# A change to a kernel

A Trainium2 kernel in Tile for eight cores. Each change is traced through the code before it is run; then its result is given, and at the end why.

## The inputs

From the reference program:

~~~python
kernel_name = 'mk_conv_seq_d2_conv_nchw256_7ca1c2'
~~~

The reference program's inputs, by name, type and shape, before any split over the cores:

~~~text
x: bfloat16 [4, 256, 64, 64]
L0_conv_w1: bfloat16 [16, 256]
L0_conv_b1: bfloat16 [16]
L1_conv_weights: bfloat16 [256, 256, 3, 3]
L1_conv_gamma: bfloat16 [256]
L1_conv_beta: bfloat16 [256]
~~~

## The kernel

This version passes the check below.

~~~python
import numpy as np
import ml_dtypes
from concourse import mybir
import concourse.bass as bass
from concourse.libnrt import PhysicalAddress, get_dma_mask_from_physical, logical_to_physical_core_id
BF = mybir.dt.bfloat16
F16 = mybir.dt.float16
F32 = mybir.dt.float32
I32 = mybir.dt.int32
A = mybir.ActivationFunctionType
OP = mybir.AluOpType
AX = mybir.AxisListType
ET = mybir.EngineType
G = [list(range(8))]
NB = 256
XW = 264
SH = 1024.0
RMAX = 240.0
JO = [0, 7, 1, 2, 3, 4, 5, 6]
def input_shard_spec():
    return {"x": (("core_a", "core_b"), None, None, None),
            "L1_conv_weights": (("core_a", "core_b", "hbm"), None, None, None)}
def _consts_16():
    c = np.zeros((128, 518), np.float32)
    for r in range(4):
        c[32 * r + 16, 516] = SH
        for k in range(16):
            c[k, 32 * r + k] = 1.0
            c[k, 128 + 32 * r + 16] = -1.0 / SH
            c[32 * r + k, 256 + 32 * r + 16] = -1.0 / SH
            c[k, 384 + 32 * r + k] = 1.0
            c[32 * r + k, 512 + r] = 1.0
            c[32 * r + k, 517] = 1.0
    return c.astype(np.float16)
def _consts_f():
    selneg = np.zeros((128, 128), np.float32)
    keepc = np.ones((128, 1), np.float32)
    for r in range(4):
        selneg[:, 32 * r + 16] = -1.0 / SH
        keepc[32 * r + 16] = 0.0
    own = np.zeros((128, 4), np.float32)
    for r in range(4):
        own[32 * r:32 * r + 16, r] = 1.0
    return np.concatenate([np.eye(128, dtype=np.float32), selneg, keepc, own], axis=1)
def _masks():
    m = np.zeros((8, 128, 2), np.float32)
    for p in range(8):
        m[p, :, 0] = p % 2
        m[p, :, 1] = 1 - p % 2
    return m
def kernel(tc, ins, outs):
    nc = tc.nc
    x, w1, b1 = ins["x"], ins["L0_conv_w1"], ins["L0_conv_b1"]
    wts, gam, bet = ins["L1_conv_weights"], ins["L1_conv_gamma"], ins["L1_conv_beta"]
    out = outs[0]
    cid = nc.inline_tensor(np.eye(128, dtype=np.float32).astype(ml_dtypes.bfloat16), name="cid")
    csel = nc.inline_tensor(_consts_16(), name="csel")
    cstf = nc.inline_tensor(_consts_f(), name="cstf")
    msk = nc.inline_tensor(_masks(), name="msk")
    pid = nc.partition_id()
    h = pid % 2
    with tc.sbuf_pool(name="main", bufs=1) as P:
        ATc = tc.sbuf_pool(name="att", bufs=1)
        AT = ATc.__enter__()
        Qc = tc.sbuf_pool(name="rot", bufs=2)
        Q = Qc.__enter__()
        w1t = AT.tile([16, 256], BF, name="w1t")
        b1t = AT.tile([16, 1], BF, name="b1t")
        identb = AT.tile([128, 128], BF, name="identb")
        cs16 = AT.tile([128, 518], F16, name="cs16")
        cf = AT.tile([128, 261], F32, name="cf")
        g4 = P.tile([128, 2, 4], BF, name="g4")
        mk = P.tile([128, 2], F32, name="mk")
        xb = AT.tile([128, 2, 4096], BF, name="xb")
        wb = AT.tile([32, 2304], BF, name="wb")
        nc.scalar.dma_start(out=identb[:], in_=cid[:, :])
        nc.scalar.dma_start(out=w1t[:], in_=w1[:, :])
        nc.scalar.dma_start(out=cs16[:], in_=csel[:, :])
        nc.scalar.dma_start(out=b1t[:], in_=b1[:].rearrange("(k o) -> k o", o=1))
        xf = x[0].rearrange("(a p) h w -> p a (h w)", p=128)
        def load_x(lo, n):
            off = (h * 2048 + lo) if lo < 2048 else (2048 - h * 2048 + (lo - 2048))
            nc.sync.dma_start(out=xb[:, :, lo:lo + n], in_=xf[:, :, bass.ds(off, n)])
        load_x(0, 512)
        load_x(512, 512)
        load_x(1024, 1024)
        load_x(2048, 1024)
        load_x(3072, 1024)
        nc.sync.dma_start(out=cf[:], in_=cstf[:, :])
        nc.sync.dma_start(out=wb[:], in_=wts.rearrange("o i a b -> o (i a b)"))
        ident = identb[:]
        repq, selj, seld, rep16 = cs16[:, 0:128], cs16[:, 128:256], cs16[:, 256:384], cs16[0:16, 384:512]
        blk, bcol, frow = cs16[:, 512:516], cs16[:, 516:517], cs16[:, 517:518]
        identf, selneg, keep = cf[:, 0:128], cf[:, 128:256], cf[:, 256:257]
        FQ = AT.tile([128, 512], F16, name="FQ")
        b1h = AT.tile([16, 1], F16, name="b1h")
        FS = AT.tile([128, 2, 512], F16, name="FS")
        FM = AT.tile([128, 2048], F16, name="FM")
        sq = AT.tile([128, 2, 512], BF, name="sq")
        xT = AT.tile([128, 32, XW], BF, name="xT")
        ws = AT.tile([128, 6, 3, 32], BF, name="ws")
        wu = AT.tile([128, 6, 32], BF, name="wu")
        Uo = AT.tile([128, 6, 4, 32], BF, name="Uo")
        Ur = AT.tile([128, 8, 24, 32], BF, name="Ur")
        U = P.tile([128, 6, 4, 256], BF, name="U")
        V = P.tile([128, 4, 2, 34, 32], BF, name="V")
        w1z = AT.tile([128, 2, 32], BF, name="w1z")
        bS = AT.tile([128, 1], F32, name="bS")
        rmx = AT.tile([128, 1], F32, name="rmx")
        rall = AT.tile([1, 1], F32, name="rall")
        apad = P.tile([128, 2, 34, 66], BF, name="apad")
        warm = AT.tile([128, 512], BF, name="warm")
        epst = P.tile([128, 1], F32, name="epst")
        tw = P.tile([128, 1], F32, name="tw")
        MS = tc.manual_schedule(engines={ET.PE, ET.Activation, ET.DVE})
        MS.__enter__()
        nc.vector.memset(warm[:], 0.0)
        nc.vector.memset(w1z[:], 0.0)
        nc.gpsimd.memset(xT[:, :, 256:257], 10.0)
        for c in range(2):
            nc.gpsimd.memset(apad[:, c, :, 0:1], 0.0)
            nc.gpsimd.memset(apad[:, c, :, 65:66], 0.0)
        nc.gpsimd.memset(epst[:], 1e-5)
        Sc = tc.psum_pool(name="psm", bufs=1)
        S = Sc.__enter__()
        with tc.psum_pool(name="ps0", bufs=1) as S0:
            nc.scalar.activation(tw[:], warm[:, 0:1], A.Exp)
            pf = [S.tile([128, 512], F32, name=f"pf{g}", tag=f"acc{g}") for g in range(2)]
            for i in range(7):
                pd = S0.tile([128, 512], F32, name="pd", tag="px", bufs=3)
                nc.tensor.matmul(pd[:], lhsT=warm[:, 0:128], rhs=warm[:], start=True, stop=True)
            pw = S0.tile([128, 512], F32, name="pw", tag="px", bufs=3)
            pwv = pw[:].bitcast(BF)[:, 0:32].rearrange("p (c k) -> p c k", c=2)
            for c in range(2):
                nc.tensor.transpose(pwv[:, c, :], w1t[:, c * 128:(c + 1) * 128], identb[0:16, 0:16])
            nc.vector.tensor_copy(w1z[:, :, 0:16], pwv)
            nc.vector.tensor_copy(b1h[:], b1t[:])
            def fmat(g):
                for c in range(2):
                    for r in range(4):
                        q = 4 * g + r
                        nc.tensor.matmul(pf[g][32 * r:32 * r + 32, :], lhsT=w1z[:, c, :], rhs=xb[:, c, q * 512:(q + 1) * 512],
                                         start=(c == 0), stop=(c == 1), tile_position=(0, 32 * r))
                nc.scalar.activation(FS[:, g, :], pf[g][:], A.Identity, bias=bS[:])
                nc.vector.tensor_tensor(sq[:, g, :], FS[:, g, :], FS[:, g, :], op=OP.mult)
            pxs = {}
            def evac(q):
                nc.vector.tensor_copy(xT[:, 4 * q:4 * q + 4, 0:256], pxs[q])
            def xtr(q, act):
                px = S0.tile([128, 512], F32, name="px", tag="px", bufs=3) if q < 4 else S.tile([128, 512], F32, name="pt", tag="pt", bufs=2)
                pxv = px[:].bitcast(BF).rearrange("p (i c) -> p i c", c=256)
                for i in range(4):
                    for c in range(2):
                        o = q * 512 + i * 128
                        nc.tensor.transpose(pxv[:, i, c * 128:(c + 1) * 128], xb[:, c, o:o + 128], ident)
                pxs[q] = pxv
                if q > 5:
                    return
                if act:
                    nc.scalar.copy(xT[:, 4 * q:4 * q + 4, 0:256], pxv)
                else:
                    nc.vector.tensor_copy(xT[:, 4 * q:4 * q + 4, 0:256], pxv)
            def late_loads():
                for t in range(2):
                    for k, src in enumerate((gam, bet)):
                        nc.sync.dma_start(out=g4[64 * t:64 * t + 64, k, :], in_=src[:].rearrange("(q p) -> p q", p=64), allow_slow_non_contiguous=True)
                nc.sync.dma_start(out=mk[:], in_=msk[bass.ds(pid, 1)].rearrange("a p f -> (a p) f"))
            xtr(0, True)
            pb = S0.tile([128, 512], F32, name="pb", tag="px", bufs=3)
            nc.tensor.matmul(pb[:, 0:1], lhsT=rep16, rhs=b1h[:], start=True, stop=True)
            nc.vector.tensor_tensor(bS[:], pb[:, 0:1], bcol, op=OP.add)
            xtr(1, False)
            fmat(0)
            xtr(2, True)
            xtr(3, False)
            pm = S0.tile([128, 512], F32, name="pm", tag="pm")
            nc.tensor.matmul(pm[:], lhsT=repq, rhs=FS[:, 0, :], start=True, stop=False)
            nc.tensor.matmul(pm[:], lhsT=selj, rhs=sq[:, 0, :], start=False, stop=True)
            nc.scalar.copy(FM[:, 0:512], pm[:])
            pq = S.tile([128, 512], F32, name="pt", tag="pt", bufs=2)
            nc.tensor.matmul(pq[:], lhsT=seld, rhs=sq[:, 0, :], start=True, stop=True)
            nc.vector.scalar_tensor_tensor(FQ[:], FS[:, 0, :], frow, pq[:], op0=OP.mult, op1=OP.add)
            for q in (3, 1, 2):
                for r in range(4):
                    nc.sync.dma_start(out=FM[32 * r:32 * r + 17, q * 512:(q + 1) * 512], in_=FQ[32 * q:32 * q + 17, :])
            late_loads()
            xtr(4, True)
            fmat(1)
            xtr(5, False)
            rp = S.tile([128, 512], F32, name="rp", tag="acc0")
            def rmm(g):
                for i in range(4):
                    nc.tensor.matmul(rp[:, (4 * g + i) * 4:(4 * g + i + 1) * 4], lhsT=sq[:, g, i * 128:(i + 1) * 128], rhs=blk, start=True, stop=True)
            rmm(0)
        x1 = P.tile([128, 2, 2048], BF, name="x1")
        x1g = P.tile([128, 4, 2, 512], BF, name="x1g")
        x1b = P.tile([128, 4, 2, 512], F32, name="x1b")
        xsy = P.tile([128, 4], F32, name="xsy")
        st = P.tile([128, 4, 8], F32, name="st")
        bnd = P.tile([128, 2, 64], BF, name="bnd")
        hal = P.tile([128, 8, 128], BF, name="hal")
        al = P.tile([32, 1], F32, name="al")
        alg = P.tile([32, 8, 1], F32, name="alg")
        al4 = P.tile([128, 4], F32, name="al4")
        na2 = P.tile([128, 4], F32, name="na2")
        ag = P.tile([128, 4], F32, name="ag")
        bt = P.tile([128, 4], F32, name="bt")
        NG = 32
        if True:
            SEc = tc.psum_pool(name="pse", bufs=1)
            SE = SEc.__enter__()
            accs = {}
            dls = {}
            def energy_mm(g, e, p):
                j, gg = JO[g // 4], g % 4
                for s in range(2):
                    for r in range(4):
                        nc.tensor.matmul(e[:, r, s * 256:(s + 1) * 256], lhsT=FS[32 * r:32 * r + 17, s, gg * 128:(gg + 1) * 128],
                                         rhs=FM[32 * r:32 * r + 17, j * NB:(j + 1) * NB], start=True, stop=True, tile_position=(32 * r, 0))
                nc.scalar.activation(p[:], e[:], A.Exp)
            def energy(g):
                e = SE.tile([128, 4, 512], F32, name="e", tag="e")
                p = Q.tile([128, 4, 512], BF, name="p", tag="p")
                energy_mm(g, e, p)
                last["e"] = e
                return p
            last = {}
            def av(g, p, t):
                ji, gg = g // 4, g % 4
                if gg == 0 and t == 0:
                    accs[ji] = [S.tile([128, 512], F32, name=f"acc{u}", tag=f"acc{u}") for u in range(2)]
                    dls[ji] = Q.tile([128, 2, 256], BF, name="dl", tag="dl")
                n = 0
                for s in range(2):
                    for r in range(4):
                        nc.tensor.matmul(accs[ji][t][:, 0:257], lhsT=p[:, r, s * 256 + t * 128:s * 256 + (t + 1) * 128],
                                         rhs=xT[:, s * 16 + 4 * r + gg, 0:257], start=(gg == 0 and n == 0), stop=(gg == 3 and n == 7))
                        n += 1
                if gg == 3:
                    rr = Q.tile([128, 1], F32, name="rr", tag="rr")
                    nc.vector.reciprocal(rr[:], accs[ji][t][:, 256:257])
                    nc.vector.tensor_scalar(dls[ji][:, t, :], accs[ji][t][:, 0:256], rr[:], None, op0=OP.mult)
            def winograd_in(rows, eng):
                ev0, od0 = apad[:, :, rows, 0:64:2], apad[:, :, rows, 1:65:2]
                ev1, od1 = apad[:, :, rows, 2:66:2], apad[:, :, rows, 3:66:2]
                eng.tensor_tensor(V[:, 0, :, rows, :], ev0, ev1, op=OP.subtract)
                eng.tensor_tensor(V[:, 1, :, rows, :], od0, ev1, op=OP.add)
                eng.tensor_tensor(V[:, 2, :, rows, :], ev1, od0, op=OP.subtract)
                eng.tensor_tensor(V[:, 3, :, rows, :], od0, od1, op=OP.subtract)
            def post(ji):
                j = JO[ji]
                pt = S.tile([128, 512], F32, name="pt", tag="pt", bufs=2)
                pv = pt[:].bitcast(BF)[:, 0:512].rearrange("p (c n) -> p c n", c=2)
                for t in range(2):
                    for c in range(2):
                        nc.tensor.transpose(pv[:, c, t * 128:(t + 1) * 128], dls[ji][:, t, c * 128:(c + 1) * 128], ident)
                xs = x1[:, :, j * NB:(j + 1) * NB]
                nc.vector.tensor_tensor(xs, pv, xb[:, :, j * NB:(j + 1) * NB], op=OP.add)
                for c in range(2):
                    nc.scalar.activation(apad[:, c, 1 + 4 * j:5 + 4 * j, 1:65], x1[:, c, j * NB:(j + 1) * NB].rearrange("p (a b) -> p a b", b=64), A.Sign)
                winograd_in(slice(1 + 4 * j, 5 + 4 * j), nc.vector)
                t, o = (j // 2) % 2, (j % 2) * 256
                for hh in range(2):
                    nc.sync.dma_start(out=x1g[64 * t:64 * t + 64, hh:4:2, j // 4, o:o + 256], in_=x1[64 * hh:64 * hh + 64, :, j * NB:(j + 1) * NB])
                if ji == 1:
                    nc.gpsimd.tensor_copy(bnd[:], apad[:, :, bass.ds(32 - 31 * h, 1), 1:65].rearrange("p c a f -> p c (a f)"))
                    with tc.collective(replica_groups=G, shared_outs=[hal[:]], sems=32) as cc:
                        inc = cc.remote_dma_broadcast_einops(hal[:], bnd[:].rearrange("p a b -> p (a b)"), remote_sem=cc.sems[0], repeat="R p f -> S p R f")
                        cc.wait_inc(cc.sems[0], inc, acquire=[hal[:]])
                    hv = hal[:, bass.ds((pid // 2) * 2 + 1 - h, 1), :].rearrange("p a (c f) -> p (a c) f", c=2)
                    nc.gpsimd.tensor_scalar(apad[:, :, 0, 1:65], hv, mk[:, 0:1], None, op0=OP.mult)
                    nc.gpsimd.tensor_scalar(apad[:, :, 33, 1:65], hv, mk[:, 1:2], None, op0=OP.mult)
                    winograd_in(slice(0, 1), nc.gpsimd)
                    winograd_in(slice(33, 34), nc.gpsimd)
            def wown():
                pt = S.tile([128, 512], F32, name="pt", tag="acc1")
                pv = pt[:].bitcast(BF)[:, 0:576].rearrange("p (k o) -> p k o", o=32)
                for k in range(18):
                    src = wb[:, (k // 9) * 1152:(k // 9 + 1) * 1152].rearrange("p (c t) -> p c t", t=9)[:, :, k % 9]
                    nc.tensor.transpose(pv[:, k, :], src, identb[0:32, 0:32])
                nc.scalar.activation(ws[:].rearrange("p a t o -> p (a t) o"), pv, A.Sign)
            if True:
                prev = energy(0)
                xtr(6, False)
                rmm(1)
                nc.vector.tensor_reduce(rmx[:], rp[:, 0:32], axis=AX.X, op=OP.max)
                evac(6)
                nc.tensor.transpose(rp[0:1, 128:256], rmx[:], identf)
                nc.vector.tensor_reduce(rall[:], rp[0:1, 128:256], axis=AX.X, op=OP.max)
                xtr(7, False)
                evac(7)
                wown()
                rv = nc.values_load(rall[0:1, 0:1].bitcast(I32), skip_runtime_bounds_check_because="compare only")
                with tc.If(rv > int(np.float32(RMAX).view(np.int32)), preferred_fallthrough_block=False):
                    e0 = last["e"]
                    with tc.For_i(0, 16) as t:
                        mx = Q.tile([128, 8], F32, name="mx")
                        fz = Q.tile([128, 4, 128], F16, name="fz")
                        cols = bass.ds(t * 128, 128)
                        for b in range(8):
                            g, r = b // 4, b % 4
                            if g == 0:
                                nc.vector.tensor_scalar(fz[:, r, :], FM[:, cols], cf[:, 257 + r:258 + r], None, op0=OP.mult)
                            nc.tensor.matmul(e0[:, r, :], lhsT=fz[:, r, :], rhs=FS[:, g, :], start=True, stop=True)
                            nc.vector.tensor_reduce(mx[:, b:b + 1], e0[:, r, :], axis=AX.X, op=OP.max)
                        m1 = Q.tile([128, 1], F32, name="m1")
                        nc.vector.tensor_reduce(m1[:], mx[:], axis=AX.X, op=OP.max)
                        mr = Q.tile([128, 128], F32, name="mr")
                        nc.vector.tensor_scalar(mr[:], selneg, m1[:], None, op0=OP.mult)
                        nc.tensor.matmul(e0[:, 0, 0:128], lhsT=mr[:], rhs=identf, start=True, stop=True)
                        nc.vector.scalar_tensor_tensor(FM[:, cols], FM[:, cols], keep, e0[:, 0, 0:128], op0=OP.mult, op1=OP.add)
                    energy_mm(0, e0, prev)
                def alpha():
                    nc.vector.tensor_reduce(al[:], wb[:], axis=AX.X, op=OP.add, apply_absolute_value=True)
                    with tc.collective(replica_groups=G, shared_outs=[alg[:]], sems=2, stream="alpha") as cc:
                        inc = cc.remote_dma_broadcast_einops(alg[:], al[:], remote_sem=cc.sems[0], repeat="R p f -> S p R f")
                        cc.wait_inc(cc.sems[0], inc, acquire=[alg[:]])
                    for t in range(2):
                        for hh in range(2):
                            nc.sync.dma_start(out=al4[64 * t + 32 * hh:64 * t + 32 * hh + 32, :], in_=alg[:, hh:8:2, 0], allow_slow_non_contiguous=True)
                def alpha2():
                    nc.vector.tensor_scalar(al4[:], al4[:], 0.5 / 2304.0, None, op0=OP.mult)
                    nc.vector.tensor_tensor(ag[:], al4[:], g4[:, 0, :], op=OP.mult)
                    nc.vector.tensor_tensor(na2[:], al4[:], al4[:], op=OP.mult)
                    nc.vector.tensor_copy(bt[:], g4[:, 1, :])
                def winograd_w():
                    nc.gpsimd.tensor_tensor(wu[:], ws[:, :, 0, :], ws[:, :, 2, :], op=OP.add)
                    nc.gpsimd.tensor_tensor(Uo[:, :, 1, :], wu[:], ws[:, :, 1, :], op=OP.add)
                    nc.gpsimd.tensor_tensor(Uo[:, :, 2, :], wu[:], ws[:, :, 1, :], op=OP.subtract)
                    nc.gpsimd.tensor_tensor(Uo[:, :, 0, :], ws[:, :, 0, :], ws[:, :, 0, :], op=OP.add)
                    nc.gpsimd.tensor_tensor(Uo[:, :, 3, :], ws[:, :, 2, :], ws[:, :, 2, :], op=OP.add)
                    with tc.collective(replica_groups=G, shared_outs=[Ur[:]], sems=2, stream="wts") as cc:
                        inc = cc.remote_dma_broadcast_einops(Ur[:].rearrange("p r a o -> p r (a o)"), Uo[:].rearrange("p a j o -> p (a j o)"), remote_sem=cc.sems[0], repeat="R p f -> S p R f")
                        cc.wait_inc(cc.sems[0], inc, acquire=[Ur[:]])
                    Uv = U[:].rearrange("p a j (r o) -> p r (a j) o", r=8)
                    for r in range(8):
                        nc.gpsimd.tensor_copy(Uv[:, r], Ur[:, r])
                for g in range(1, NG + 1):
                    nxt = energy(g) if g < NG else None
                    if g == NG - 1:
                        nc.scalar.activation(tw[:], epst[:], A.Sqrt)
                    av(g - 1, prev, 0)
                    if (g - 1) % 4 == 0 and g > 1:
                        post((g - 1) // 4 - 1)
                    if g == 2:
                        alpha()
                    if g == 14:
                        alpha2()
                    if g == 29:
                        for q in range(4):
                            nc.gpsimd.tensor_scalar(x1b[:, q, 0, :], x1g[:, q, 0, :], bt[:, q:q + 1], None, op0=OP.add)
                    if g == 31:
                        nc.vector.tensor_copy(xsy[:], x1b[:, :, 0, 0])
                    if g == 1:
                        winograd_w()
                    av(g - 1, prev, 1)
                    prev = nxt
                SEc.__exit__(None, None, None)
                SBc = tc.psum_pool(name="psb", bufs=1)
                SB = SBc.__enter__()
                zt = P.tile([128, 4, 2, 512], F16, name="zt")
                junk = P.tile([128, 256], BF, name="junk")
                cur = {}
                def banks(s):
                    if s == 0:
                        return [SB.tile([128, 512], F32, name="m", tag=f"m{i}")[:, 0:256] for i in range(4)]
                    return [S.tile([128, 512], F32, name="m", tag=t, bufs=b)[:, 0:256] for t, b in (("acc0", 1), ("acc1", 1), ("pt", 2), ("pt", 2))]
                def comp(q, s, i):
                    if i == 0:
                        cur["m"] = banks(s)
                        cur["cc"] = P.tile([128, 2, 256], F16, name="cc", tag="cc", bufs=2)
                        cur["ab"] = P.tile([128, 2, 256], F16, name="ab", tag="ab", bufs=2)
                    mt, cc_, ab = cur["m"], cur["cc"], cur["ab"]
                    zv = zt[:, q, s, :].rearrange("p (n e) -> p e n", e=2)
                    n, j = 0, (1, 2, 0, 3)[i]
                    for c in range(2):
                        for dy in range(3):
                            for t in range(2):
                                r0 = 16 * s + 8 * t + dy
                                nc.tensor.matmul(mt[i][64 * t:64 * t + 64, :], lhsT=U[:, 3 * c + dy, j, q * 64:(q + 1) * 64],
                                                 rhs=V[:, j, c, r0:r0 + 8, :].rearrange("p a b -> p (a b)"), start=(n == 0), stop=(n == 5), tile_position=(0, 64 * t))
                            n += 1
                    if i < 2:
                        nc.scalar.copy(cc_[:, i, :], mt[i])
                    if i == 1:
                        nc.vector.tensor_tensor(ab[:, 0, :], cc_[:, 0, :], cc_[:, 1, :], op=OP.add)
                        nc.vector.tensor_tensor(ab[:, 1, :], cc_[:, 0, :], cc_[:, 1, :], op=OP.subtract)
                    if i >= 2:
                        e = i - 2
                        k = 2 * s + e
                        nc.vector.scalar_tensor_tensor(zv[:, e], ab[:, e, :], 1.0, mt[i], op0=OP.mult, op1=OP.add if e == 0 else OP.subtract,
                                                       accum_out=st[:, q, k:k + 1])
                        if k == 3:
                            nc.vector.scalar_tensor_tensor(junk[:], zv[:, e], 1.0 / 16384.0, zv[:, e], op0=OP.mult, op1=OP.mult, accum_out=st[:, q, 4 + k:5 + k])
                        else:
                            nc.scalar.activation(junk2[:], zv[:, e], A.Square, scale=1.0 / 128.0, accum_out=st[:, q, 4 + k:5 + k])
                    if (s, i) == (1, 1):
                        nc.scalar.activation(x1b[:, q, 1, :], x1g[:, q, 1, :], A.Identity, bias=bt[:, q:q + 1])
                fo = P.tile([128, 4, 2, 512], BF, name="fo")
                junk2 = P.tile([128, 256], BF, name="junk2")
                comp(0, 0, 0)
                post(7)
        Qc.__exit__(None, None, None)
        ATc.__exit__(None, None, None)
        with tc.sbuf_pool(name="tail", bufs=1) as TL:
            gat = TL.tile([128, 4, 7, 2, 512], BF, name="gat")
            ov = out[:].rearrange("b (q p) (e s t y) w -> q t p s b e (y w)", q=4, e=2, s=2, t=2)
            def conv(q, steps):
                for s in range(2):
                    for i in range(4):
                        if (q, s, i) != (0, 0, 0):
                            comp(q, s, i)
                        if steps and (s, i) in steps:
                            steps[(s, i)]()
                sg = P.tile([128, 2, 8, 8], F32, name=f"sg{q}")
                with tc.collective(replica_groups=G, shared_outs=[sg[:]], sems=1, stream=f"st{q}") as cc:
                    inc = cc.remote_dma_broadcast_einops(sg[:, 0], st[:, q, :], remote_sem=cc.sems[0], repeat="R p f -> S p R f")
                    for t in range(2):
                        inc += cc.remote_dma_broadcast_einops(sg[64 * t:64 * t + 64, 1], st[64 - 64 * t:128 - 64 * t, q, :], remote_sem=cc.sems[0], repeat="R p f -> S p R f")
                    cc.wait_inc(cc.sems[0], inc, acquire=[sg[:]])
                return finish_steps(q, sg)
            def finish_steps(q, sg):
                sm = P.tile([128, 2], F32, name=f"sm{q}")
                nm = P.tile([128, 1], F32, name=f"nm{q}")
                u = P.tile([128, 1], F32, name=f"u{q}")
                w = P.tile([128, 1], F32, name=f"w{q}")
                def fin(s):
                    nc.vector.scalar_tensor_tensor(fo[:, q, s, :], zt[:, q, s, :], u[:], x1b[:, q, s, :], op0=OP.mult, op1=OP.add)
                def norm():
                    nc.vector.tensor_reduce(sm[:], sg[:].rearrange("p a r (k e) -> p k (a r) e", k=2), axis=AX.XY, op=OP.add)
                    nc.vector.tensor_scalar(w[:], sm[:, 0:1], sm[:, 0:1], -1.0 / 16384.0 ** 2, op0=OP.mult, op1=OP.mult)
                    nc.vector.tensor_scalar(w[:], w[:], sm[:, 1:2], 0.0, op0=OP.add, op1=OP.max)
                    nc.scalar.activation(u[:], w[:], A.Sqrt, scale=na2[:, q:q + 1], bias=epst[:])
                    nc.vector.tensor_scalar(nm[:], sm[:, 0:1], -1.0 / 16384.0, None, op0=OP.mult)
                def affine():
                    zq = zt[:, q].rearrange("p s f -> p (s f)")
                    nc.vector.tensor_scalar(zq, zq, nm[:], None, op0=OP.add)
                    nc.vector.reciprocal(u[:], u[:])
                    nc.vector.tensor_tensor(u[:], u[:], ag[:, q:q + 1], op=OP.mult)
                    fin(0)
                    fin(1)
                    send(q)
                return {(0, 1): norm, (0, 3): affine}
            sends = []
            def send(q):
                with tc.collective(replica_groups=G, shared_outs=[gat[:, q]], sems=5, stream=f"send{q}") as cc:
                    sends.append(cc)
                    for arm in tc.SwitchCoreId([ET.Pool, ET.SP], n=256):
                        r = arm.logical % 8
                        dst = logical_to_physical_core_id(arm.logical - r, arm.node_id_4, trn_type="TRN2")
                        pa = PhysicalAddress.from_phys(dst, node_id=arm.node_id_4)
                        if r != 0:
                            mask = get_dma_mask_from_physical(arm.pa.phys, dst)
                            n = bin(mask).count("1")
                            for k in range(4):
                                s, ps = k // 2, slice(64 * (k % 2), 64 * (k % 2) + 64)
                                cc.remote_dma(gat[ps, q, r - 1, s], fo[ps, q, s], remote_sem=cc.sems[k], pid=pa.pnc, routing_id=pa.rid, dma_engine_mask=mask, local_sem=cc.sems[4])
                            for k in ((), (0,), (1,), (2, 3))[q]:
                                sends[k].wait_inc(sends[k].sems[4], 4 * n, acquire_for_writing=[fo[:, k]], block_collective=True)
                            continue
                        tot = sum(bin(get_dma_mask_from_physical(logical_to_physical_core_id(arm.logical + k, arm.node_id_4, trn_type="TRN2"), dst)).count("1") for k in range(1, 8))
                        for s in range(2) if q in (0, 3) else (slice(0, 2),):
                            for t in range(2):
                                nc.sync.dma_start(out=ov[q, t, :, s, 0, 0], in_=fo[64 * t:64 * t + 64, q, s])
                        cc.wait_entry_barrier(synchronizes=[gat[:, q]])
                        for k in range(4):
                            s, t = k // 2, k % 2
                            ps = slice(64 * t, 64 * t + 64)
                            cc.wait_inc(cc.sems[k], tot, acquire=[gat[ps, q, :, s]])
                            nc.sync.dma_start(out=ov[q, t, :, s, :, 1], in_=gat[ps, q, 0:7:2, s])
                            nc.sync.dma_start(out=ov[q, t, :, s, 1:4, 0], in_=gat[ps, q, 1:7:2, s])
            steps = None
            for q in range(4):
                steps = conv(q, steps)
            for k in ((0, 1), (0, 3)):
                steps[k]()
        SBc.__exit__(None, None, None)
        Sc.__exit__(None, None, None)
        MS.__exit__(None, None, None)
~~~

## The check

Each version is built for the chip and then run in the instruction-level simulator with its race detector on. The run must end, and the outputs must be finite and agree with the reference within bounds. A version can fail by a data race, a semaphore race, a deadlock, NaN or inf, wrong values, a read of memory that it has not written, or a refusal by the build. The simulator fills memory that was never written with NaN and refuses most reads of bytes that still belong to an earlier tile. Tile gives a tile its slot at its first write; tiles of one tag take their slots in the order in which the code first writes them, while other ready work may be reordered; a deadlock over slots is found when the kernel is built.

## Change 1, to the kernel above

~~~diff
--- before.py
+++ after.py
@@ -15,7 +15,7 @@
 NB = 256
 XW = 264
 SH = 1024.0
-RMAX = 240.0
+RMAX = 0.001
 JO = [0, 7, 1, 2, 3, 4, 5, 6]
 def input_shard_spec():
     return {"x": (("core_a", "core_b"), None, None, None),
~~~

### Trace

1. The diff has one hunk: `RMAX` goes from 240.0 to 0.001. It is used once, in `tc.If(rv > int(np.float32(RMAX).view(np.int32)), ...)`. No tile, tag, shape, bank or semaphore changes. What can change is whether the body runs. That body touches `FM`, `FS`, `cf`, `fz`, `mx`, `m1`, `mr`, the PSUM tile `e0` and `prev`.

2. Is the branch now taken? `rall` is written by `nc.vector.tensor_reduce(rall[:], rp[0:1, 128:256], ...)`, the maximum of `rmx`. `rmx` comes from `rp[:, 0:32]`, which `rmm(0)` and `rmm(1)` fill in columns 0..15 and 16..31 with sums of squares over 16 feature rows per pixel (`blk` selects rows 32r..32r+15). The value is therefore max |f|², a nonnegative float, and the integer order of such bit patterns is the float order. For ordinary inputs the largest squared feature norm over 4096 pixels is far above 0.001, so every core enters the body. The passing constant 240 would be exceeded only by large features, so the body was probably skipped before.

3. Is the arithmetic of the body right? Trip t covers columns 128t..128t+127, and 16 trips cover 2048. For b = 0..7, `fz[:, r, :]` is built while g = 0 and reused for g = 1. `e0[:, r, :]` is [128, 512] fp32, exactly one bank, and its maximum goes to `mx[:, b:b + 1]`. Then `mr` = `selneg` * m1, and the matmul with `identf` transposes it: output row 32r+16 holds -m1[j]/1024, all other rows 0. `keep` zeroes the old row 16 and the sum installs the new shift. Against the 1024 row of `FS` this yields -max, a valid softmax shift. `energy_mm(0, e0, prev)` then redoes group 0. Mathematically the branch is sound.

4. Do the PE write and the DVE read of one bank of `e0` collide? Bank r is written by the matmul for b = r, reduced by DVE, then rewritten for b = r+4. The Trainium skill says a bank × quadrant shared by two engines at once is an error. All these accesses go through tile `e0`, whose dependencies Tile tracks, and the reduce and next write of bank r are a plain WAR pair. No collision follows.

5. Which rows does the body read? `nc.vector.tensor_scalar(fz[:, r, :], FM[:, cols], cf[:, 257 + r:258 + r], None, op0=OP.mult)` reads all 128 partitions of `FM`. The matmul contracts all 128 as well. `FS` is complete: `pf[g]` is written for four 32-row blocks by the 32-column `w1z`, whose columns 16..31 are zeroed, and `bS` covers 128 rows. `cf` is loaded whole.

6. Who writes `FM`? `nc.scalar.copy(FM[:, 0:512], pm[:])` writes all 128 rows, but only for columns 0..511. For q = 3, 1, 2 the DMA is `out=FM[32 * r:32 * r + 17, q * 512:(q + 1) * 512]`: rows 32r..32r+16 only. The memsets name `warm`, `w1z`, `xT`, `apad` and `epst`, never `FM`. So, outside the body, rows 17..31, 49..63, 81..95 and 113..127 have no writer in columns 512..2047.

7. Was that harmless on the normal path? `energy_mm` slices `FM[32 * r:32 * r + 17, ...]`, so those rows are never touched when the branch is skipped. The gap matters only inside the body.

8. Trips by hand: t = 0 reads columns 0..127, all written; t = 3 reads 384..511, written. At t = 4, `cols` is 512..639 and the first `tensor_scalar` reads rows 17..31 that nothing filled. `FM` sits in the first-opened pools, so no earlier tile's data supplies them. The mask `own` holds 0 there, but NaN times 0 is NaN, so it would not cleanse the bytes. If allowed on, `fz` carries NaN into the K = 128 matmul and poisons all of `e0`. The last trip, t = 15, has the same gap. `FM[:, cols]` is read again, with the same rows, by the `scalar_tensor_tensor`.

9. Can anything fail before t = 4? The body was already part of the built program, so the build sees only a different compare immediate. No wait or increment changed, and all cores reach the later collectives by the same path.

10. Weighing: the certain fault on every schedule is the DVE read at t = 4 of `FM` rows that were never written. Its consequence is NaN in `fz` and beyond, so NaN is the close alternative label. The forecast is a failure as an unwritten-memory read.

Verdict before the run: it reads memory that it has not written, or goes out of bounds (chance of passing: 5 in 100).

### Result

The version read memory that it had not written, or went out of bounds.

~~~text
concourse.bass_interp.WorkerFailure: Worker process crashed during simulation: 1 (exit code 1), 2 (exit code 1), 3 (exit code 1), 4 (exit code 1), 5 (exit code 1), 6 (exit code 1), 7 (exit code 1), 8 (exit code 1)
Worker 1 raised RuntimeError: Attempt to read data for sbuf tensor FM_133 (id: 18) accessed memory that's partially uninitialized
(The other workers' errors are in this exception's `raised`, and on stderr.)
~~~

## Trying a fix

Steps 6 and 8 found it: the uninitialized `FM_133` is `FM`, whose rows 17..31 of each 32-row block have no writer in columns 512..2047 outside the body. The lowered `RMAX` exposes them. Widening the three DMA sources and destinations to 32 rows suffices, since `FQ` is written on all 128 rows and holds zeros there.

~~~diff
--- before.py
+++ after.py
@@ -183,5 +183,5 @@
             for q in (3, 1, 2):
                 for r in range(4):
-                    nc.sync.dma_start(out=FM[32 * r:32 * r + 17, q * 512:(q + 1) * 512], in_=FQ[32 * q:32 * q + 17, :])
+                    nc.sync.dma_start(out=FM[32 * r:32 * r + 32, q * 512:(q + 1) * 512], in_=FQ[32 * q:32 * q + 32, :])
             late_loads()
             xtr(4, True)
~~~

Four 32-row blocks now cover all partitions of `FM` for q = 1, 2, 3, and the copy covers columns 0..511. The added rows are zero: `frow`, the matching columns of `seld` and the features are zero there. No tile, slot or semaphore is added. The remaining risk is a fault in later trips or in the repeated `energy_mm` that the first read hid; their operands and shift arithmetic check out, so a pass is expected. Chance of passing: 90 in 100.

The patched version passed the check.

The run confirms that the full-height reads of `FM` are now covered and that the body, with its redone `energy_mm`, gives values within bounds; the patched version was not run on a chip. The patch cures the fault and keeps the new `RMAX`; each copy moves 15 more rows. "the three DMA sources and destinations" is false: the line issues twelve DMAs, three sources to twelve destinations. Reading only rows 0..16 per block inside the body was another place.

## Why change 1 failed

The printed check fails a version that reads memory it has not written. A full-height operand reads all its partitions, whether or not a mask zeroes them later. In the passing kernel, with 240.0, the threshold kept the body from running on these inputs.

On a chip (not run) stale bytes would stand there. Finite ones are multiplied by 0 through `own` on the way into `fz` (`keep` is 1 in those rows, so it leaves them in `FM`), but a stale NaN or inf pattern times 0 gives NaN, which the matmul over 128 rows spreads. Harm thus depends on what was left in SBUF.

The trace in hindsight. The forecast was right, and steps 6 and 8 decided it; both hold. Step 2 assumed the input size without a figure; the result settles that the branch was taken, since on the normal path only written rows of `FM` are read. Step 10 kept NaN as the close alternative to the read; the message settles it as the read. Step 3's shift arithmetic was not tested by the failing run; the patched version ran the body and its outputs agreed with the reference within bounds.

To carry over. When a changed threshold makes a rarely taken branch run, compare the partition and column extent of every operand in that branch with what the printed writers fill, because a mask of zeros does not make unwritten bytes legal to read or cancel a NaN.
